# Windowed routed attention, convolutional feed-forward, banded attention and expert mixture over images

A Trainium2 kernel in raw Bass, and a series of changes to it. Each change is traced through the code, then its result is given.

The kernel runs eight images through routed window attention with a 5x5 depthwise convolution, a convolutional feed-forward layer, a second attention and a mixture of eight experts. Each engine has its own program. In the steady loop, `stages_b_to_d` works on image `n` while the convolution and window attention of `n + 1` and the projections of `n + 2` are interleaved with it. Matmul results go through two rings of PSUM slots, two in `psA` and three in `psB`; `a_ready` and `b_ready` count filled slots, `a_free` and `b_free` count drained ones, and `turn` gives the count that each entry waits for. Several SBUF buffers hold different data in turn, such as `KV` and `PRODUCTS`, or `w("fc2")` and `LEPE_DIAG[0]`. All ordering between engines is by counting semaphores, with most thresholds computed from the image number.

## The inputs

The reference program's inputs, by name, type and shape:

~~~text
x: float32 [8, 128, 32, 32]
L0_conv_wq: float32 [128, 128]
L0_conv_gq: float32 [128]
L0_conv_bq: float32 [128]
L0_conv_wkv: float32 [256, 128]
L0_conv_gkv: float32 [256]
L0_conv_bkv: float32 [256]
L0_conv_w_lepe: float32 [128, 1, 5, 5]
L0_conv_b_lepe: float32 [128]
L0_conv_w_fc1: float32 [512, 128]
L0_conv_g_fc1: float32 [512]
L0_conv_b_fc1: float32 [512]
L0_conv_w_dw: float32 [512, 1, 3, 3]
L0_conv_b_dw: float32 [512]
L0_conv_w_fc2: float32 [128, 512]
L0_conv_g_fc2: float32 [128]
L0_conv_b_fc2: float32 [128]
L1_attn_Wq: float32 [128, 128]
L1_attn_bq: float32 [128]
L1_attn_Wk: float32 [128, 128]
L1_attn_bk: float32 [128]
L1_attn_Wv: float32 [128, 128]
L1_attn_bv: float32 [128]
L1_attn_Wo: float32 [128, 128]
L1_attn_bo: float32 [128]
L1_ffn_router_w: float32 [8, 128]
L1_ffn_w1: float32 [8, 128, 128]
L1_ffn_b1: float32 [8, 128]
L1_ffn_w2: float32 [8, 128, 128]
L1_ffn_b2: float32 [8, 128]
~~~

## The kernel

This version passes the check below. Parts that the changes do not touch are left out, as marked.

~~~python
from contextlib import ExitStack
import concourse.bass as bass
from concourse import mybir
F32 = mybir.dt.float32
F32R = mybir.dt.float32r
U32 = mybir.dt.uint32
ALU = mybir.AluOpType
ACT = mybir.ActivationFunctionType
AX = mybir.AxisListType
IMAGES, C, SIDE = 8, 128, 32
TOK = SIDE * SIDE
HALF = TOK // 2
WIN_SIDE = SIDE // 2
WINS = WIN_SIDE * WIN_SIDE
WTILES = WINS // 128
PX = 4
SLOTS = 4
KEYS = SLOTS * PX
HEADS_A, CH_A = 8, 16
SCALE_A = float(C) ** -0.5
LSIDE = SIDE + 4
TAPS5 = 25
GROUPS = 4
MSIDE = SIDE + 2
QUADS = GROUPS * 4
PAIRS = GROUPS // 2
TAPS3 = 9
DIAGONALS = QUADS * 3
WEIGHT_DMAS = 2 + 4 * (3 + 1) + 4 * (1 + PAIRS)
HEADS_C, CH_C = 4, 32
TT = TOK // 128
UNITS = TT * HEADS_C
AHEAD = 3
P_BUFFERS = AHEAD
PROJECTED = 21
TURNED_BUFFERS = 2 * HEADS_C
LN_EPS = 1e-5
TABLES = 6
EXPERTS = 8
BAND = 2 * TOK - 128
SECTIONS = [("wqkv", 384), ("qkv_bias", 384), ("fc1", 512), ("fc2", 512), ("attn_q", 384), ("attn_k", 384),
# ... lines 42 to 47 left out
COLUMN = {}
# ... lines 49 to 52 left out
PACKED = _at
# ... lines 54 to 60 left out
    def slot(self, name):
        return self.place[name][0]
    def turn(self, name, n):
        s, k = self.place[name]
        return n * self.uses[s] + k + 1
# ... lines 66 to 72 left out
    def slot(self, name):
        return self.place[name]
    def turn(self, name, m):
        s = self.place[name]
        if isinstance(m, int):
            before = self.emitted[:self.emitted.index((name, m)) + 1]
            return sum(self.place[other] == s for other, _ in before)
        on_slot = [other for other in self.body if self.place[other] == s]
        first = sum(self.place[other] == s for other, _ in self.first)
        return (m - self.ahead(name)) * len(on_slot) + first + on_slot.index(name) + 1
ROUTED = ["windows", "logits"] + [("qkv", t, p) for t in range(WTILES) for p in range(PX)] + [("v", 0), ("v", 1)]
LEPE = [("lepe", b) for b in range(2)]
RING_A = ImageRing([(name, 0) for name in ROUTED],
# ... lines 86 to 88 left out
    def __init__(self, entries, early, slots):
        super().__init__(entries, slots)
        self.entries, self.early = entries, early
    def turn(self, name, n):
        s, k = self.place[name]
        on_slot = [other for other in self.early if self.place[other][0] == s]
        if name in self.early:
            if isinstance(n, int) and n == 0:
                return on_slot.index(name) + 1
            n = n - 1
        turn = n * self.uses[s] + k + 1 + len(on_slot)
        if isinstance(n, int) and n == IMAGES - 1:
            turn -= sum(self.entries.index(other) < self.entries.index(name) for other in on_slot)
        return turn
NEXT_IMAGE = 4
# ... lines 104 to 126 left out
        if e in (NEXT_IMAGE, NEXT_IMAGE + 1):
            order.append(("fc1", e - NEXT_IMAGE))
    return order
ORDER_B = main_order()
RING_B = EarlyRing(ORDER_B, [("fc1", 0), ("fc1", 1)], 3)
PROJECTIONS_AFTER = {"router": [(0, 0)], "combine": [(0, 1), (0, 2)], ("hidden", 1): [(0, 3), (1, 0)],
                     "start completed": [(1, 1), (1, 2)], ("expert", 0): [(1, 3)]}
LEPE_PASSES = 2
LEPE_GROUPS = [(a, tap) for a in range(LEPE_PASSES) for tap in range(TAPS5 + 1)]
LEPE_BEFORE = {("dw", 0, 0): 12, ("dw", 1, 0): 8, "fc2": 10, ("centred", 0, 0): 6, ("var", 0, 0): 5, ("rstd", 0, 0): 6, "v": 5}
LEPE_DMAS = 16
VALUE_STEPS = 5 * PX
LINKS_A1 = 20
LINKS_A2 = 14
EARLY_STEPS = 8
LATE_STEPS = 2
LINKS_B = 67 - 4 - TT
def hybrid_layers(nc, x, x_by_window, packed, gains, out, table):
    with ExitStack() as ctx:
        def sb(name, shape, dt=F32):
            return ctx.enter_context(nc.sbuf_tensor(name, shape, dt))
        def sem(name):
            return ctx.enter_context(nc.semaphore(name))
        W = sb("W", [128, PACKED])
        def w(name, a=0, b=None):
            at, width = COLUMN[name]
            return W[:, at + a:at + (width if b is None else b)]
        def col(name, i=0):
            return w(name, i, i + 1)
        X = sb("X", [128, TOK])
        Q = sb("Q", [128, WTILES, PX, C])
        KV = sb("KV", [128, WTILES, PX, 2 * C])
        V_PAD = sb("V_PAD", [128, LSIDE, LSIDE])
        KVSEL = sb("KVSEL", [128, WTILES, KEYS, 2 * C])
        PROD = sb("PROD", [128, KEYS * C])
        S = [sb("S", [128, PX, KEYS, HEADS_A])[:],
             KVSEL[:, 0, :, 0:PX * HEADS_A].rearrange("p k (q h) -> p q k h", q=PX)]
        SUMS = sb("SUMS", [128, WTILES, 2, PX * HEADS_A])
        TOP = sb("TOP", [128, WTILES, 8])
        CHOSEN = sb("CHOSEN", [128, WTILES, 8], U32)
        XLEPE = sb("XLEPE", [128, TOK])
        X_SUM4, QWIN, KWIN = (PROD[:, i * WINS:(i + 1) * WINS] for i in range(3))
        PRODUCTS = [KV[:, i].rearrange("p x c -> p (x c)") for i in range(2)]
        IMAGE_0_PROD = KV[:].rearrange("p t x c -> p (t x c)")
        TAPS = PROD[:, 512:512 + GROUPS * TAPS3].rearrange("p (g dx dy) -> p g dx dy", g=GROUPS, dx=3)
        DW_STAGE = PROD[:, 576:576 + QUADS].rearrange("p (q g) -> p q g", q=4)
        FC1_STAGE = PROD[:, 1024:1024 + 128 * GROUPS].rearrange("p (g q c) -> p g q c", g=GROUPS, q=4)
        XR = sb("XR", [128, TOK])
        DIAG = sb("DIAG", [128, GROUPS * TAPS3, 32])
        early_taps = COLUMN["fc2"][1] // 32
        LEPE_DIAG = [w("fc2").rearrange("p (k c) -> p k c", c=32),
                     sb("LEPE_DIAG", [128, TAPS5 - early_taps, 32])[:]]
        FC2 = sb("FC2", [128, PAIRS * 4, C])
        FC1_COLS = sb("FC1_COLS", [128, 2 * GROUPS])
        DW_COLS = sb("DW_COLS", [128, 4, PAIRS])
        STACKED = sb("STACKED", [128, 2 * HEADS_C * TOK])
        QS = STACKED[:, 0:HEADS_C * TOK].rearrange("p (h n) -> p h n", h=HEADS_C)
        KS = STACKED[:, HEADS_C * TOK:2 * HEADS_C * TOK].rearrange("p (h n) -> p h n", h=HEADS_C)
        H1_PAD = sb("H1_PAD", [128, 2, MSIDE, MSIDE])
        STD = sb("STD", [128, 2, TT // 2])
        PT = sb("PT", [128, TURNED_BUFFERS, TT, 128])
        H2 = PT[:, 0:GROUPS].rearrange("p g t q -> p (g t q)").rearrange("p (a q n) -> p a q n", a=PAIRS, q=4)
        TN = sb("TN", [128, TOK])
        SQ = sb("SQ", [128, TOK])
        ATT = SQ
        V = sb("V", [128, TT, C])
        P = sb("P", [128, P_BUFFERS, TOK])
        HG = P
        LEPE_OUT = P[:, 2]
        UNUSED = sb("UNUSED", [128, 1])
        NEGMAX = sb("NEGMAX", [128, P_BUFFERS, 2])
        L = sb("L", [128, TT, HEADS_C])
        RT = TN[:, HALF + 2 * C:HALF + 3 * C]
        ACC = PT[:, GROUPS]
        spare = PT[:, GROUPS + 1].rearrange("p t q -> p (t q)")
        PROBS, BEST, BEST_AT, COMB, PICK = (
            spare[:, i * TT * EXPERTS:(i + k) * TT * EXPERTS] for i, k in ((0, 1), (1, 1), (2, 1), (3, 1), (4, 2)))
        PROBS, BEST, BEST_AT, COMB = (v.rearrange("p (t e) -> p t e", t=TT) for v in (PROBS, BEST, BEST_AT, COMB))
        BEST_AT = BEST_AT.bitcast(U32)
        PICK = PICK.rearrange("p (k t e) -> p k t e", k=2, t=TT)
        RSTAT = spare[:, 6 * TT * EXPERTS:6 * TT * EXPERTS + 4 * TT].rearrange("p (i t) -> p i t", i=4)
        BEST_ATF, BEST_W = (spare[:, at:at + 2 * TT].rearrange("p (t k) -> p t k", t=TT)
                            for at in (7 * TT * EXPERTS, 8 * TT * EXPERTS))
        COMB_T = PT[0:EXPERTS, GROUPS - 1].rearrange("p t q -> p (t q)")
        psA = [ctx.enter_context(nc.psum_tensor(f"psA{i}", [128, HALF], F32)) for i in range(2)]
        psB = [ctx.enter_context(nc.psum_tensor(f"psB{i}", [128, 2 * HALF], F32)) for i in range(3)]
# ... lines 213 to 217 left out
        a_free = [sem(f"a_free{i}") for i in range(2)]
        b_ready = [sem(f"b_ready{i}") for i in range(3)]
        b_free = [sem(f"b_free{i}") for i in range(3)]
        xsum_ready, kv_ready, table_in = sem("xsum_ready"), sem("kv_ready"), sem("table_in")
        v_ready, diag_ready, win_ready, chosen_ready = sem("v_ready"), sem("diag_ready"), sem("win_ready"), sem("chosen_ready")
        kvsel_in = [sem(f"kvsel_in{t}") for t in range(WTILES)]
        products_ready, products_summed = sem("products_ready"), sem("products_summed")
        s_ready, e_ready, attended_ready = sem("s_ready"), sem("e_ready"), sem("attended_ready")
        pv_done, value_step, sums_ready = sem("pv_done"), sem("value_step"), sem("sums_ready")
        lepe_half_done, lepe_copied, lepe_in, x1_ready = sem("lepe_half_done"), sem("lepe_copied"), sem("lepe_in"), sem("x1_ready")
        h1_ready, h2_ready, x2_ready = sem("h1_ready"), sem("h2_ready"), sem("x2_ready")
        centred_ready, square_ready, std_ready, rstd_ready, norm_ready = (
            sem("centred_ready"), sem("square_ready"), sem("std_ready"), sem("rstd_ready"), sem("norm_ready"))
        table_loaded = sem("table_loaded")
        high_ready, qk_ready, vt_ready = sem("high_ready"), sem("qk_ready"), sem("vt_ready")
        scaled_ready, p_ready = sem("scaled_ready"), sem("p_ready")
        rx_ready, att_ready = sem("rx_ready"), sem("att_ready")
        sum_ready, rsub_ready, rexp_ready = sem("sum_ready"), sem("rsub_ready"), sem("rexp_ready")
        comb_ready, combt_ready = sem("comb_ready"), sem("combt_ready")
# ... lines 237 to 242 left out
        def pooled_before(m, t):
            return 0 if isinstance(m, int) and m == 0 else WTILES * m - 1 + t
        def products_before(m, t):
            return 2 * PX * pooled_before(m, t)
        def fence(engine):
            engine.sem_inc(fences[engine.engine.name], 1)
        block = ctx.enter_context(nc.Block())
        @block.sync
        def _(sp):
            def load_x(m):
                sp.dma_start(X[:], x_by_window[bass.ds(m, 1)].rearrange("a c n -> (a c) n")).then_inc(x_in, 16)
            def load_raster(m):
                if not (isinstance(m, int) and m == 0):
                    sp.wait_ge(x1_ready, m)
                sp.dma_start(XLEPE[:], x[bass.ds(m, 1)].rearrange("a c n -> (a c) n")).then_inc(raster_in, 16)
            def x_is_free(m):
                for h in range(2):
                    sp.wait_ge(a_ready[RING_A.slot(("v", h))], RING_A.turn(("v", h), m - 1))
                sp.wait_ge(xsum_ready, m)
            def store_table(m):
                sp.wait_ge(kv_ready, m + 1)
                fence(sp)
                for t in range(WTILES):
                    if not (isinstance(m, int) and m == 0):
                        sp.wait_ge(kvsel_in[t], 16 * SLOTS * m)
                sp.dma_start(table_rows, KV[:].rearrange("p t x c -> p t (x c)")).then_inc(table_in, 16)
            def store_out(n):
                sp.wait_ge(out_ready, n + 1)
                sp.dma_start(out[bass.ds(n, 1)].rearrange("a (t p) c -> p (a t) c", p=128), ACC).then_inc(out_done, 16)
            def spread_lepe(m):
                sp.wait_ge(lepe_copied, 2 * (m + 1))
                for a in range(LEPE_PASSES):
                    for b in range(2):
                        r, at = 2 * a + b, HALF * b + 256 * a
                        for c in range(4):
                            sp.dma_start(XLEPE[32 * r:32 * r + 32, 256 * c:256 * c + 256],
                                         LEPE_OUT[32 * c:32 * c + 32, at:at + 256]).then_inc(lepe_in, 16)
            def image_traffic(n, second, first, after):
                if second is not None:
# ... lines 282 to 292 left out
            for q in range(4):
                rows = slice(32 * q, 32 * q + 32)
                for dx in range(3):
                    sp.dma_start(TAPS[rows, :, dx], gains[32 * dx:32 * dx + 32, 512:512 + DIAGONALS].rearrange(
                        "c (g q dy) -> q c g dy", g=GROUPS, q=4)[q]).then_inc(weights_in, 16)
                at = COLUMN["g_fc1"][0]
                sp.dma_start(FC1_COLS[rows], packed[:, at:at + 2 * GROUPS].rearrange("(c q) k -> q c k", q=4)[q]
# ... lines 300 to 327 left out
        def _(pe):
# ... lines 329 to 337 left out
            def a_project(m, t, p):
# ... lines 339 to 341 left out
                at = p * WINS + t * 128
                pe.matmul(ps[:, 0:384], X[:, at:at + 128], w("wqkv"), **whole).then_inc(done, 1)
            def a_values(m, h):
                ps, done = open_a(("v", h), m)
                pe.matmul(ps[:], w("wqkv", 256, 384), X[:, h * HALF:(h + 1) * HALF], **whole).then_inc(done, 1)
            def a_windows(m):
                pe.wait_ge(xsum_ready, m + 1)
                ps, done = open_a("windows", m)
                pe.matmul(ps[:, 0:WINS], w("wqkv", 0, 128), X_SUM4, **whole)
                pe.matmul(ps[:, WINS:2 * WINS], w("wqkv", 128, 256), X_SUM4, **whole).then_inc(done, 1)
            def a_logits(m):
                pe.wait_ge(win_ready, 2 * (m + 1))
                ps, done = open_a("logits", m)
                for t in range(WTILES):
                    mm = pe.matmul(ps[:, t * WINS:(t + 1) * WINS], QWIN[:, t * 128:(t + 1) * 128], KWIN, **whole)
                mm.then_inc(done, 1)
            def a_attended(m, t):
                image_0 = isinstance(m, int) and m == 0
                pe.wait_ge(attended_ready, WTILES if image_0 else WTILES * m + t + 1)
                ps, done = open_a(("attended", t), m)
                for p in range(PX):
                    mm = pe.transpose(ps[:, p * 128:(p + 1) * 128], Q[:, t, p, :], ident)
                mm.then_inc(done, 1)
            def lepe_taps(m, groups):
                for a, tap in groups:
                    if (a, tap) == LEPE_GROUPS[0]:
                        pe.wait_ge(diag_ready, 8)
                        pe.wait_ge(v_ready, PX * (m + 1))
                        for b in range(2):
                            pe.wait_ge(a_free[b], RING_A.turn(("lepe", b), m))
                        fence(pe)
                    if (a, tap) == (1, 0):
                        pe.wait_ge(lepe_half_done, 2 * (m + 1))
                        fence(pe)
                    if (a, tap) == (0, TAPS5):
                        pe.wait_ge(raster_in, 16 * (m + 1))
                        fence(pe)
                    dy, dx = divmod(tap, 5)
                    for c in range(4):
                        for b in range(2):
                            rows = slice(64 * a + 32 * b, 64 * a + 32 * b + 32)
                            if tap < TAPS5:
                                late, k = divmod(tap, early_taps)
                                weights = LEPE_DIAG[late][rows, k, :]
                                values = V_PAD[rows, 8 * c + dy:8 * c + dy + 8, dx:dx + SIDE]
                            else:
                                weights, values = ident[rows, rows], XLEPE[rows, 256 * c:256 * c + 256]
                            mm = pe.matmul(psA[b][32 * c:32 * c + 32, 256 * a:256 * a + 256], weights, values,
                                           start=tap == 0, stop=tap == TAPS5)
                            if (a, tap) == (0, TAPS5) and c == 3:
                                mm.then_inc(lepe_half_done, 1)
                            if (a, tap) == LEPE_GROUPS[-1] and c == 3:
                                mm.then_inc(a_ready[b], 1)
            def a_first_half(m):
                a_windows(m)
                a_logits(m)
                for t in range(WTILES):
                    for p in range(PX):
                        a_project(m, t, p)
                for h in range(2):
                    a_values(m, h)
            def emit(name, n):
# ... lines 404 to 406 left out
                if kind == "fc1" and i == 0:
                    pe.wait_ge(x1_ready, n + 1)
                if kind == "dw":
                    pe.wait_ge(h1_ready, GROUPS * n + 2 * i + 2)
# ... lines 411 to 435 left out
                elif kind == "dw":
# ... lines 437 to 441 left out
                    for tap in range(TAPS3):
                        dx, dy = divmod(tap, 3)
                        for q in range(4):
# ... lines 445 to 450 left out
                            if tap == TAPS3 - 1 and q == 1:
                                mm.then_inc(b_ready[low], 1)
                elif kind == "fc2":
                    for k in range(4 * PAIRS):
# ... lines 455 to 497 left out
                elif kind == "expert":
                    for t in range(TT):
                        mm = pe.matmul(ps[:, t * 128:(t + 1) * 128], HG[:, i % 2, t * 128:(t + 1) * 128],
                                       w("w2", 128 * i, 128 * i + 128), **whole)
                mm.then_inc(b_ready[s], 1)
            def start_completed(n):
                s = RING_B.slot("start")
                pe.wait_ge(combt_ready, n + 1)
                for t in range(TT):
                    cols = slice(t * 128, (t + 1) * 128)
                    mm = pe.matmul(psB[s][:, cols], COMB_T[:, cols], w("b2")[0:EXPERTS], start=False,
                                   stop=t % (TT // 2) == TT // 2 - 1)
                mm.then_inc(b_ready[s], 1)
            def times_values(c, part, n):
                s = RING_A.slot(("pv", c))
                if part == 0:
                    if c == 0:
                        pe.wait_ge(vt_ready, n + 1)
                    last = HEADS_C * (c + 1) - 1
                    for u in range(last + 1 - AHEAD, last + 1) if c == TT - 1 else [last]:
                        slot = RING_B.slot(("turned", u))
                        pe.wait_ge(b_free[slot], RING_B.turn(("turned", u), n) + 1)
                    pe.wait_ge(a_free[s], RING_A.turn(("pv", c), n))
                for t in range(part * TT // HEADS_C, (part + 1) * TT // HEADS_C):
                    for h in range(HEADS_C):
                        rows = slice(CH_C * h, CH_C * (h + 1))
                        pe.matmul(psA[s][rows, 0:128], V[:, t, rows], PT[:, (HEADS_C * c + h) % TURNED_BUFFERS, t, :],
                                  start=t == 0, stop=t == TT - 1)
                if part == HEADS_C - 1:
                    pe.wait_ge(rx_ready, TT * n + c + 1)
                    for h in range(HEADS_C):
                        mm = pe.matmul(psA[s][CH_C * h:CH_C * (h + 1), 128:256], L[:, c, h:h + 1].broadcast_to([128, CH_C]),
                                       ident, **whole)
                    mm.then_inc(a_ready[s], 1)
            def behind(u, n):
                c, part = divmod(u, HEADS_C)
                if c > 0:
                    times_values(c - 1, part, n)
            def stages_b_to_d(n, second, first):
                groups = list(LEPE_GROUPS)
                for name in ORDER_B:
                    if second is not None:
                        count = LEPE_BEFORE.get(name, 0)
                        lepe_taps(second, groups[:count])
                        groups = groups[count:]
                    if name not in RING_B.early:
                        emit(name, n)
                    elif second is not None:
                        emit(name, second)
                    if name[0] == "scores" and name[1] >= AHEAD:
                        behind(name[1] - AHEAD, n)
                    if name[0] == "turned" and name[1] + AHEAD >= UNITS:
                        behind(name[1], n)
                    if name == ("turned", UNITS - 1):
                        for part in range(HEADS_C):
                            times_values(TT - 1, part, n)
                    if second is not None and name in (("var", 1, 0), ("wo", 1)):
                        a_attended(second, int(name[0] == "wo"))
                    if first is not None:
                        for t, p in PROJECTIONS_AFTER.get(name, []):
                            a_project(first, t, p)
                        if name == ("centred", 1, 1):
                            a_windows(first)
                        if name == ("var", 1, 1):
                            a_logits(first)
                        if name == ("hidden", 3):
                            for h in range(2):
                                a_values(first, h)
                    if name == ("hidden", 1):
                        start_completed(n)
                        if first is not None:
                            for t, p in PROJECTIONS_AFTER["start completed"]:
                                a_project(first, t, p)
            pe.wait_ge(weights_in, 16 * WEIGHT_DMAS)
            pe.wait_ge(ready, 3)
            a_first_half(0)
            lepe_taps(0, LEPE_GROUPS)
# ... lines 575 to 577 left out
                emit(name, 0)
            a_first_half(1)
            with pe.Fori(0, IMAGES - 2) as n:
                stages_b_to_d(n, n + 1, n + 2)
            stages_b_to_d(IMAGES - 2, IMAGES - 1, None)
            stages_b_to_d(IMAGES - 1, None, None)
        @block.scalar
        def _(act):
            def a_values(m):
                for hy in range(2):
                    s = RING_A.slot(("v", hy))
                    act.wait_ge(a_ready[s], RING_A.turn(("v", hy), m))
                    for wx in range(2):
                        act.activation(V_PAD[:, 2 + hy:2 + hy + SIDE:2, 2 + wx:2 + wx + SIDE:2],
                                       psA[s][:, wx * WINS:(wx + 1) * WINS].rearrange("c (j i) -> c j i", i=WIN_SIDE),
                                       ACT.Identity, bias=col("bv_a")).then_inc(v_ready, 1)
                    act.wait_ge(v_ready, PX * m + 2 * hy + 2)
                    act.sem_inc(a_free[s], 1)
            def a_windows(m):
# ... lines 597 to 603 left out
            def lepe_copy(m):
                if not (isinstance(m, int) and m == 0):
                    act.wait_ge(lepe_in, 16 * LEPE_DMAS * m)
                for b in range(2):
                    act.wait_ge(a_ready[b], RING_A.turn(("lepe", b), m))
                    act.activation(LEPE_OUT[:, HALF * b:HALF * b + HALF], psA[b][:], ACT.Copy).then_inc(lepe_copied, 1)
                    act.wait_ge(lepe_copied, 2 * m + b + 1)
                    act.sem_inc(a_free[b], 1)
            def a_exp(t, m):
                act.wait_ge(s_ready, WTILES * m + t + 1)
                act.activation(S[t], S[t], ACT.Exp, scale=SCALE_A).then_inc(e_ready, 1)
# ... lines 615 to 622 left out
            def fc1(g, n):
                if g >= 2:
                    done = ("dw", 0, 1)
                    act.wait_ge(b_ready[RING_B.slot(done)], RING_B.turn(done, n))
                evacuate(("fc1", g), n, h1_ready, lambda ps: act.activation(
                    H1_PAD[:, g % 2, 1:1 + SIDE, 1:1 + SIDE], ps[:].rearrange("c (y x) -> c y x", y=SIDE),
                    ACT.Identity, bias=FC1_COLS[:, GROUPS + g:GROUPS + g + 1], scale=FC1_COLS[:, g:g + 1]))
            def dw(pair, x, n):
                evacuate(("dw", pair, x), n, h2_ready, *(lambda ps, h=h: act.activation(
                    H2[:, pair, 2 * x + h, :], ps[:, h * HALF:(h + 1) * HALF], ACT.Relu,
                    bias=DW_COLS[:, 2 * x + h, pair:pair + 1]) for h in range(2)))
            def centred(i, half, n):
                s = RING_B.slot(("centred", i, half))
                turn = RING_B.turn(("centred", i, half), n)
# ... lines 637 to 643 left out
            def deviation(i, half, n):
                evacuate(("var", i, half), n, std_ready, lambda ps: act.activation(
                    STD[:, half], ps[:, 0:TT // 2], ACT.Sqrt, bias=col("eps")))
            def load_table(function, turn, n):
                act.wait_ge(table_loaded, TABLES * n + turn + 1)
                act.activation(UNUSED[:], w("mean_w", 0, 1), function).then_inc(table_loaded, 1)
# ... lines 650 to 662 left out
            def stages_b_to_d(n, second, first):
                dw(0, 0, n)
                fc1(2, n)
                dw(0, 1, n)
                fc1(3, n)
                if second is not None:
                    a_exp(0, second)
                dw(1, 0, n)
                dw(1, 1, n)
                load_table(ACT.Sqrt, 0, n)
                for half in range(2):
                    centred(0, half, n)
                for half in range(2):
                    deviation(0, half, n)
                load_table(ACT.Exp, 1, n)
                if second is not None:
                    lepe_copy(second)
                    a_exp(1, second)
                for h in range(HEADS_C):
                    if h == 3:
                        exp(0, n)
                    for kind, stacked in (("q", QS), ("k", KS)):
                        if h == 3 and kind == "k":
                            turned(0, n)
                        s = RING_B.slot((kind, h))
                        act.wait_ge(b_ready[s], RING_B.turn((kind, h), n))
                        act.activation(stacked[0:96, h].bitcast(F32R), psB[s][0:96, :], ACT.Identity,
                                       bias=col(f"b{kind}_c", h)[0:96]).then_inc(high_ready, 1)
                exp(1, n)
                for u in range(1, UNITS):
                    if u + 1 < UNITS:
                        exp(u + 1, n)
                    turned(u, n)
                    if u == PROJECTED + 3:
                        centred(1, 0, n)
                load_table(ACT.Sqrt, 2, n)
                deviation(1, 0, n)
                if first is not None:
                    a_windows(first)
                centred(1, 1, n)
                deviation(1, 1, n)
                load_table(ACT.Exp, 3, n)
                act.wait_ge(rsub_ready, n + 1)
                act.activation(PROBS, PROBS, ACT.Exp).then_inc(rexp_ready, 1)
                load_table(ACT.Gelu, 4, n)
                def gelu(e):
                    evacuate(("hidden", e), n, hg_ready, lambda ps: act.activation(
                        HG[:, e % 2, :], ps[:], ACT.Gelu, bias=col("b1", e)))
                gelu(0)
                evacuate("combine", n, combt_ready, lambda ps: act.activation(COMB_T[:], ps[0:EXPERTS, :], ACT.Copy))
                gelu(1)
                evacuate("start", n, acc_ready, lambda ps: act.activation(
                    ACC.rearrange("p t c -> p (t c)"), ps[:], ACT.Copy))
                for e in range(2, EXPERTS):
                    gelu(e)
                    if first is not None and e == 3:
                        a_values(first)
                    if second is not None and e - 2 in (NEXT_IMAGE, NEXT_IMAGE + 1):
                        fc1(e - 2 - NEXT_IMAGE, second)
                load_table(ACT.Exp, 5, n)
            act.wait_ge(weights_in, 16 * WEIGHT_DMAS)
            act.wait_ge(ready, 3)
            a_windows(0)
            a_values(0)
# ... lines 727 to 738 left out
        def _(dve):
            class Chain:
                def __init__(self, counter, per_image):
                    self.counter, self.per_image = counter, per_image
                def at_image(self, n, done=0):
                    self.base, self.k = n * self.per_image, done
                def mark(self, ins):
                    self.k += 1
                    ins.then_inc(self.counter, 1)
                def settle(self):
                    if self.k:
                        dve.wait_ge(self.counter, self.base + self.k)
# ... lines 751 to 753 left out
                def check(self):
                    assert self.k == self.per_image, (self.counter, self.k)
            first_chain, chain_b = Chain(dve_a1, LINKS_A1), Chain(dve_b, LINKS_B)
            image_0_chain, later_chain = Chain(dve_a2_image_0, LINKS_A2 + 4 * PX), Chain(dve_a2, LINKS_A2)
            def second_chain(m):
                return image_0_chain if isinstance(m, int) and m == 0 else later_chain
            def first_half(m):
                chain = first_chain
                def sums():
                    chain.at_image(m)
                    dve.wait_ge(x_in, 16 * (m + 1))
                    if not (isinstance(m, int) and m == 0):
                        dve.wait_ge(attended_ready, WTILES * m)
                    dve.tensor_reduce(X_SUM4, X[:].rearrange("c (p w) -> c w p", p=PX), AX.X,
                                      ALU.add).then_inc(xsum_ready, 1)
                def rows(t, p):
                    if t == 0 and p == 0 and not (isinstance(m, int) and m == 0):
                        dve.wait_ge(table_in, 16 * m)
                    s = RING_A.slot(("qkv", t, p))
                    dve.wait_ge(a_ready[s], RING_A.turn(("qkv", t, p), m))
                    bias = w("qkv_bias")
                    chain.mark(dve.tensor_tensor(Q[:, t, p, :], psA[s][:, 0:128], bias[:, 0:128], ALU.add))
                    chain.mark(dve.tensor_tensor(KV[:, t, p, :], psA[s][:, 128:384], bias[:, 128:384], ALU.add))
                    chain.settle()
                    dve.sem_inc(a_free[s], 1)
                    if t == WTILES - 1 and p == PX - 1:
                        dve.sem_inc(kv_ready, 1)
                        chain.check()
# ... lines 782 to 795 left out
            def second_half(m):
# ... lines 797 to 808 left out
                def sum_products(t, i):
# ... lines 810 to 812 left out
                    dve.tensor_reduce(S[t][:, q, keys, :], PRODUCTS[i % 2].rearrange("p (k h c) -> p k h c", h=HEADS_A, c=CH_A),
                                      AX.X, ALU.add).then_inc(products_summed, 1)
                def less_maximum(t):
                    top, by_head = SUMS[:, t, 0, :], S[t].rearrange("p q k h -> p q h k")
# ... lines 817 to 822 left out
                    dve.tensor_tensor(S[t], S[t], top.rearrange("p (q h) -> p q h", q=PX).unsqueeze(2)
                                      .broadcast_to([128, PX, KEYS, HEADS_A]), ALU.subtract).then_inc(s_ready, 1)
                def sum_keys(t):
                    dve.wait_ge(e_ready, WTILES * m + t + 1)
# ... lines 827 to 836 left out
                def attend(t, q):
# ... lines 838 to 840 left out
                    if q == PX - 1:
# ... lines 842 to 844 left out
                        dve.tensor_tensor(heads, heads, SUMS[:, t, 1, :].unsqueeze(2)
                                          .broadcast_to([128, PX * HEADS_A, CH_A]), ALU.mult).then_inc(attended_ready, 1)
                def key_steps(t):
                    if not (alone and t == 1):
# ... lines 849 to 851 left out
                def value_steps(t):
                    return [step for q in range(PX)
                            for step in (lambda t=t, q=q: multiply_values(t, q), lambda t=t, q=q: attend(t, q))]
                second_keys = key_steps(1)
                steps = key_steps(0) + [lambda: less_maximum(0)] + second_keys[:4] + [lambda: sum_keys(0)]
                steps += second_keys[4:] + [lambda: less_maximum(1), lambda: sum_keys(1)]
                return steps + (value_steps(1) if alone else [])
            def window_residual(m, t):
                if t == 0:
                    dve.wait_ge(lepe_in, 16 * LEPE_DMAS * (m + 1))
                dims = dict(j=WIN_SIDE, hy=2, i=WIN_SIDE, wx=2)
                s = RING_A.slot(("attended", t))
                dve.wait_ge(a_ready[s], RING_A.turn(("attended", t), m))
                for p in range(PX):
                    hy, wx = divmod(p, 2)
                    place = XLEPE[:].rearrange("c (j hy i wx) -> c hy j i wx", **dims)[:, hy, 8 * t:8 * t + 8, :, wx]
                    second_chain(m).mark(dve.scalar_tensor_tensor(
                        out=place, in0=psA[s][:, p * 128:(p + 1) * 128].rearrange("c (j i) -> c j i", j=8),
                        scalar=col("b_lepe"), in1=place, op0=ALU.add, op1=ALU.add))
                second_chain(m).settle()
                dve.sem_inc(a_free[s], 1)
            def to_stream(m):
                if not (isinstance(m, int) and m == 0):
                    s = RING_B.slot("start")
                    dve.wait_ge(b_ready[s], RING_B.turn("start", m - 1))
                dve.tensor_copy(XR[:], XLEPE[:]).then_inc(x1_ready, 1)
                second_chain(m).check()
            def stages_b_to_d(n, second, first):
# ... lines 880 to 894 left out
                def columns(half):
                    return slice(half * HALF, (half + 1) * HALF)
# ... lines 897 to 911 left out
                def scale_scores(u):
                    ps, free = arrived(("scores", u))
                    b = u % P_BUFFERS
                    if u == 2 and second is not None:
                        dve.wait_ge(lepe_in, 16 * LEPE_DMAS * (second + 1))
                    at = TOK - 128 - 128 * (u // HEADS_C)
                    fence(dve)
                    dve.tensor_tensor_reduce(P[:, b, :], ps[:], w("band", at, at + TOK), 1.0, -3.0e38,
                                             ALU.mult, ALU.max, NEGMAX[:, b, 0:1]).then_inc(free, 1)
                    negate_maximum(u)
                def negate_maximum(u):
                    s, b = RING_B.slot(("scores", u)), u % P_BUFFERS
                    dve.wait_ge(b_free[s], RING_B.turn(("scores", u), n) + 1)
                    dve.tensor_scalar(NEGMAX[:, b, 1:2], NEGMAX[:, b, 0:1], -1.0, None,
                                      ALU.mult).then_inc(scaled_ready, 1)
                def normaliser(c):
                    dve.wait_ge(p_ready, UNITS * n + HEADS_C * (c + 1))
# ... lines 929 to 1050 left out
            for q in range(4):
                rows, shape = slice(32 * q, 32 * q + 32), [32, GROUPS * TAPS3, 32]
                last = dve.tensor_tensor(DIAG[rows], ident[rows, rows].unsqueeze(1).broadcast_to(shape),
                                         taps[rows].unsqueeze(2).broadcast_to(shape), ALU.mult)
            last.then_inc(ready, 1)
            dve.wait_ge(ready, 3)
            image_0_chain.at_image(0)
            for step in first_half(0) + second_half(0):
# ... lines 1059 to 1069 left out
        def _(pool):
            def gathers(m, t):
                if t == 0:
                    pool.wait_ge(chosen_ready, m + 1)
                    pool.wait_ge(table_in, 16 * (m + 1))
                    if not (isinstance(m, int) and m == 0):
                        pool.wait_ge(pv_done, 1)
                    fence(pool)
                for s in range(SLOTS):
                    pool.indirect_dma_start(
                        KVSEL[:, t, PX * s:PX * (s + 1), :].rearrange("p x c -> p (x c)"), None, table,
                        bass.IndirectOffsetOnAxis(ap=CHOSEN[:, t, s:s + 1], axis=0)).then_inc(kvsel_in[t], 16)
            def key_product(m, t, i):
                if i == 0:
                    pool.wait_ge(kvsel_in[t], 16 * SLOTS * (m + 1))
                if t == 1 or i > 1:
                    pool.wait_ge(products_summed, products_before(m, t) + i - 1)
                q, half = divmod(i, 2)
                keys = slice(half * KEYS // 2, (half + 1) * KEYS // 2)
                pool.tensor_tensor(PRODUCTS[i % 2].rearrange("p (k c) -> p k c", c=C), KVSEL[:, t, keys, 0:C],
                                   Q[:, t, q, :].unsqueeze(1).broadcast_to([128, KEYS // 2, C]), ALU.mult
                                   ).then_inc(products_ready, 1)
            def values(m, t):
                done = VALUE_STEPS * pooled_before(m, t)
                pool.wait_ge(e_ready, WTILES * m + t + 1)
                for q in range(PX):
                    fence(pool)
                    pool.tensor_tensor(PROD[:].rearrange("p (k h c) -> p k h c", k=KEYS, h=HEADS_A),
                                       KVSEL[:, t, :, C:2 * C].rearrange("p k (h c) -> p k h c", h=HEADS_A),
                                       S[t][:, q].unsqueeze(3).broadcast_to([128, KEYS, HEADS_A, CH_A]),
                                       ALU.mult).then_inc(value_step, 1)
                    done = done + 1
                    pool.wait_ge(value_step, done)
                    for keys in (8, 4, 2, 1):
                        into = PROD[:, 0:keys * C] if keys > 1 else Q[:, t, q, :]
                        pool.tensor_tensor(into, PROD[:, 0:keys * C], PROD[:, keys * C:2 * keys * C], ALU.add
                                           ).then_inc(value_step, 1)
                        done = done + 1
                        pool.wait_ge(value_step, done)
                pool.wait_ge(sums_ready, WTILES * m + t + 1)
                heads = Q[:, t].rearrange("p q (h c) -> p (q h) c", h=HEADS_A)
                pool.tensor_tensor(heads, heads, SUMS[:, t, 1, :].unsqueeze(2).broadcast_to([128, PX * HEADS_A, CH_A]),
                                   ALU.mult).then_inc(attended_ready, 1)
            pool.memset(V_PAD[:], 0.0).then_inc(ready, 1)
            pool.memset(H1_PAD[:], 0.0).then_inc(ready, 1)
            for s in range(2):
                pool.sem_inc(a_free[s], 1)
            for s in range(3):
                pool.sem_inc(b_free[s], 1)
            pool.sem_inc(out_done, 16)
            pool.sem_inc(table_loaded, 1)
            pool.wait_ge(weights_in, 16 * WEIGHT_DMAS)
            pool.wait_ge(ready, 3)
            for q in range(4):
                rows = slice(32 * q, 32 * q + 32)
                for late, taps in enumerate((slice(0, early_taps), slice(early_taps, TAPS5))):
                    shape = [32, taps.stop - taps.start, 32]
                    pool.tensor_tensor(LEPE_DIAG[late][rows], ident[rows, rows].unsqueeze(1).broadcast_to(shape),
                                       w("lepe_w")[rows, taps].unsqueeze(2).broadcast_to(shape), ALU.mult
                                       ).then_inc(diag_ready, 1)
                    pool.wait_ge(diag_ready, 2 * q + late + 1)
            def window_stage(m):
                for t in range(WTILES):
                    gathers(m, t)
                for t in range(WTILES):
                    for i in range(2 * PX):
                        key_product(m, t, i)
                for t in range(WTILES):
                    values(m, t)
            for t in range(WTILES):
                gathers(0, t)
            for i in range(2 * PX):
                key_product(0, 0, i)
            values(0, 0)
            window_stage(1)
            with pool.Fori(0, IMAGES - 2) as n:
                window_stage(n + 2)
def kernel(**inputs):
    import numpy as np
# ... lines 1149 to 1152 left out
    def cols(v):
        return v.reshape(-1, 128).T
    def everywhere(v):
        return np.broadcast_to(v.reshape(1, -1), (128, v.size))
    L0 = {k[8:]: v for k, v in a.items() if k.startswith("L0_conv_")}
    L1 = {k[3:]: v for k, v in a.items() if k.startswith("L1_")}
    def thrice(m):
        rows = m.shape[0]
        return np.broadcast_to(m.reshape(rows, HEADS_C, 1, CH_C), (rows, HEADS_C, 3, CH_C)).reshape(rows, -1)
    def by_quarter(m):
        return m.transpose(0, 2, 1, 3).reshape(GROUPS, 128, -1)
# ... lines 1164 to 1166 left out
    eye[:96] = np.tile(np.eye(32, dtype=f32), (3, 1))
# ... lines 1168 to 1171 left out
    parts = {
# ... lines 1173 to 1195 left out
        "iota": np.broadcast_to(np.tile(np.arange(EXPERTS, dtype=f32), TT), (128, TT * EXPERTS)),
# ... lines 1197 to 1210 left out
    args = [nc.dram_tensor(k, v.shape, F32, kind="ExternalInput").ap() for k, v in arrays.items()]
    out = nc.dram_tensor("out_dram", (IMAGES, TOK, C), F32, kind="ExternalOutput").ap()
    table = nc.dram_tensor("window_table", (WINS, PX * 2 * C), F32).ap()
# ... lines 1214 to 1218 left out
~~~

## The check

Each version is built for the chip and then run in the instruction-level simulator with its race detector on. The run must end, and the outputs must be finite and agree with the reference within bounds. A version can fail by a data race (a PSUM bank conflict among them), a semaphore race, a deadlock, NaN or inf, wrong values, a read of memory that it has not written, or a refusal by the build. The simulator fills memory that was never written with NaN and refuses most reads of bytes that still belong to an earlier tile.

## Change 1, to the kernel above

~~~diff
--- before.py
+++ after.py
@@ -133,7 +133,9 @@
                      "start completed": [(1, 1), (1, 2)], ("expert", 0): [(1, 3)]}
 LEPE_PASSES = 2
 LEPE_GROUPS = [(a, tap) for a in range(LEPE_PASSES) for tap in range(TAPS5 + 1)]
-LEPE_BEFORE = {("dw", 0, 0): 12, ("dw", 1, 0): 8, "fc2": 10, ("centred", 0, 0): 6, ("var", 0, 0): 5, ("rstd", 0, 0): 6, "v": 5}
+POOL_TAPS = 10
+SHARED_GROUPS = [(a, tap) for a, tap in LEPE_GROUPS if not TAPS5 - POOL_TAPS <= tap < TAPS5]
+LEPE_BEFORE = {("dw", 0, 0): 6, ("dw", 1, 0): 6, "fc2": 6, ("centred", 0, 0): 5, ("var", 0, 0): 3, ("rstd", 0, 0): 3, "v": 3}
 LEPE_DMAS = 16
 VALUE_STEPS = 5 * PX
 LINKS_A1 = 20
@@ -167,6 +169,7 @@
         XLEPE = sb("XLEPE", [128, TOK])
         X_SUM4, QWIN, KWIN = (PROD[:, i * WINS:(i + 1) * WINS] for i in range(3))
         PRODUCTS = [KV[:, i].rearrange("p x c -> p (x c)") for i in range(2)]
+        TAP = KV[:, 0].rearrange("p x c -> p (x c)")
         IMAGE_0_PROD = KV[:].rearrange("p t x c -> p (t x c)")
         TAPS = PROD[:, 512:512 + GROUPS * TAPS3].rearrange("p (g dx dy) -> p g dx dy", g=GROUPS, dx=3)
         DW_STAGE = PROD[:, 576:576 + QUADS].rearrange("p (q g) -> p q g", q=4)
@@ -224,6 +227,7 @@
         products_ready, products_summed = sem("products_ready"), sem("products_summed")
         s_ready, e_ready, attended_ready = sem("s_ready"), sem("e_ready"), sem("attended_ready")
         pv_done, value_step, sums_ready = sem("pv_done"), sem("value_step"), sem("sums_ready")
+        tap_ready, lepe_done = sem("tap_ready"), sem("lepe_done")
         lepe_half_done, lepe_copied, lepe_in, x1_ready = sem("lepe_half_done"), sem("lepe_copied"), sem("lepe_in"), sem("x1_ready")
         h1_ready, h2_ready, x2_ready = sem("h1_ready"), sem("h2_ready"), sem("x2_ready")
         centred_ready, square_ready, std_ready, rstd_ready, norm_ready = (
@@ -534,7 +538,7 @@
                 if c > 0:
                     times_values(c - 1, part, n)
             def stages_b_to_d(n, second, first):
-                groups = list(LEPE_GROUPS)
+                groups = list(SHARED_GROUPS)
                 for name in ORDER_B:
                     if second is not None:
                         count = LEPE_BEFORE.get(name, 0)
@@ -769,6 +773,8 @@
                 def rows(t, p):
                     if t == 0 and p == 0 and not (isinstance(m, int) and m == 0):
                         dve.wait_ge(table_in, 16 * m)
+                        if not isinstance(m, int):
+                            dve.wait_ge(lepe_done, POOL_TAPS * (m - 1))
                     s = RING_A.slot(("qkv", t, p))
                     dve.wait_ge(a_ready[s], RING_A.turn(("qkv", t, p), m))
                     bias = w("qkv_bias")
@@ -859,6 +865,8 @@
             def window_residual(m, t):
                 if t == 0:
                     dve.wait_ge(lepe_in, 16 * LEPE_DMAS * (m + 1))
+                    if not (isinstance(m, int) and m == 0):
+                        dve.wait_ge(lepe_done, POOL_TAPS * m)
                 dims = dict(j=WIN_SIDE, hy=2, i=WIN_SIDE, wx=2)
                 s = RING_A.slot(("attended", t))
                 dve.wait_ge(a_ready[s], RING_A.turn(("attended", t), m))
@@ -1089,6 +1097,21 @@
                 pool.tensor_tensor(PRODUCTS[i % 2].rearrange("p (k c) -> p k c", c=C), KVSEL[:, t, keys, 0:C],
                                    Q[:, t, q, :].unsqueeze(1).broadcast_to([128, KEYS // 2, C]), ALU.mult
                                    ).then_inc(products_ready, 1)
+            def last_taps(m):
+                pool.wait_ge(lepe_in, 16 * LEPE_DMAS * (m + 1))
+                pool.wait_ge(v_ready, PX * (m + 1))
+                acc = XLEPE[:].rearrange("c (y x) -> c y x", y=SIDE)
+                product = TAP.rearrange("c (y x) -> c y x", y=SIDE)
+                for k in range(POOL_TAPS):
+                    tap = TAPS5 - POOL_TAPS + k
+                    dy, dx = divmod(tap, 5)
+                    done = POOL_TAPS * (m - 1) + k + 1
+                    fence(pool)
+                    pool.tensor_scalar(product, V_PAD[:, dy:dy + SIDE, dx:dx + SIDE], col("lepe_w", tap), 0.0,
+                                       ALU.mult, ALU.add).then_inc(tap_ready, 1)
+                    pool.wait_ge(tap_ready, done)
+                    pool.tensor_tensor(acc, acc, product, ALU.add).then_inc(lepe_done, 1)
+                    pool.wait_ge(lepe_done, done)
             def values(m, t):
                 done = VALUE_STEPS * pooled_before(m, t)
                 pool.wait_ge(e_ready, WTILES * m + t + 1)
@@ -1136,6 +1159,7 @@
                         key_product(m, t, i)
                 for t in range(WTILES):
                     values(m, t)
+                last_taps(m)
             for t in range(WTILES):
                 gathers(0, t)
             for i in range(2 * PX):
~~~

The change moves the last ten taps of the 5x5 convolution, for images from 1 on, from the tensor engine to `last_taps` on GpSimd, with `TAP` as scratch. Two things are to be checked: whether `V_PAD` keeps an image's values until `last_taps` has read them, and whether `TAP`, which shares bytes with `KV` and `PRODUCTS`, is free of other accesses while `last_taps` uses it.

`last_taps(m)` reads `V_PAD` ten times and brings `lepe_done` to `POOL_TAPS * m`, each add following its product through `tap_ready`. The next writer is the scalar engine's `a_values(m + 1)`, which waits on `a_ready` for the `v` entries. The tensor engine opens those after the eight `qkv` entries in the two `psA` slots, and `qkv` entries are freed by `dve.sem_inc(a_free[s], 1)` in `rows`. In the loop, `rows(0, 0)` of image m + 1 first waits for `lepe_done` of 10·m. The reads are finished before `V_PAD` changes.

`TAP` is `KV[:, 0]`, 4 × 256 = 1024 columns, the bytes of `PRODUCTS[0]`. Image m's `store_table` is over, because `gathers` waits for `table_in` of 16·(m + 1). The vector engine's sums of `PRODUCTS` precede `less_maximum(1)`, which needs all of `S[1]`; its `s_ready` leads to `e_ready`, on which `values(m, 1)` waits before `last_taps` begins. The next write to `KV` is `rows` of image m + 1, behind the same count of 10·m. `window_residual` also waits for that count, so `XLEPE` holds all taps.

Verdict: it passes the check.

Result: the version passed the check.

## Change 2, on top of change 1

~~~diff
--- before.py
+++ after.py
@@ -588,6 +588,8 @@
         @block.scalar
         def _(act):
             def a_values(m):
+                if not isinstance(m, int):
+                    act.wait_ge(lepe_done, POOL_TAPS * (m - 1))
                 for hy in range(2):
                     s = RING_A.slot(("v", hy))
                     act.wait_ge(a_ready[s], RING_A.turn(("v", hy), m))
@@ -865,8 +867,6 @@
             def window_residual(m, t):
                 if t == 0:
                     dve.wait_ge(lepe_in, 16 * LEPE_DMAS * (m + 1))
-                    if not (isinstance(m, int) and m == 0):
-                        dve.wait_ge(lepe_done, POOL_TAPS * m)
                 dims = dict(j=WIN_SIDE, hy=2, i=WIN_SIDE, wx=2)
                 s = RING_A.slot(("attended", t))
                 dve.wait_ge(a_ready[s], RING_A.turn(("attended", t), m))
~~~

The change adds a `lepe_done` wait to the scalar engine's `a_values` and removes the one in `window_residual`. Two things are to be checked: whether the in-place additions to `XLEPE` by `window_residual` and by `last_taps` are ordered against each other, and whether `to_stream` copies `XLEPE` only after all ten GpSimd taps of that image are in it.

`window_residual(m, t)` reads and writes `place`, a view of `XLEPE`, on the vector engine; `last_taps(m)` reads and writes all of `XLEPE` on GpSimd ten times. Both start after `lepe_in` of `16 * LEPE_DMAS * (m + 1)`, so that wait does not separate them. The vector engine's other wait is `a_ready` for `("attended", t)`. That transpose waits for `attended_ready`, which GpSimd raises at the end of `values`, ahead of `last_taps(m)` in `window_stage`.

For image 1, then, the vector engine is ordered after `values(1, 1)` at most, and after none of the twenty GpSimd instructions that follow. Its first `scalar_tensor_tensor` can read `XLEPE` while taps are being added, and either engine's sum can be overwritten by the other. This is a race on `XLEPE`.

The new wait in `a_values` holds back the scalar engine's write to `V_PAD` for the next image and orders nothing here. `to_stream` itself waits only for `start` before its copy; whatever else may order it, it stands behind `window_residual` in the same queue and is met later.

Verdict: it fails with a data race.

Result: the version failed with a data race.

~~~text
RaceCondition: Single-core race (core 0)
READ(XLEPE) without proper synchronization with prior op WRITE(XLEPE) which is Pool instruction #138, but this READ is only synchronized with Pool instructions through #118.
Prior Instruction I-9377 :  PL TensorTensor wait:S[tap_ready]>=10 out=[dt.float32@XLEPE_set:[[1024, 128], [1, 1024]]] in=[dt.float32@XLEPE_set:[[1024, 128], [1, 1024]], dt.float32@KV_set:[[2048, 128], [1, 1024]]] op=AluOpType.add  update:S[lepe_done]++1
[cut]
~~~

## Change 3, on top of change 1

~~~diff
--- before.py
+++ after.py
@@ -773,8 +773,6 @@
                 def rows(t, p):
                     if t == 0 and p == 0 and not (isinstance(m, int) and m == 0):
                         dve.wait_ge(table_in, 16 * m)
-                        if not isinstance(m, int):
-                            dve.wait_ge(lepe_done, POOL_TAPS * (m - 1))
                     s = RING_A.slot(("qkv", t, p))
                     dve.wait_ge(a_ready[s], RING_A.turn(("qkv", t, p), m))
                     bias = w("qkv_bias")
~~~

The change removes the vector engine's `lepe_done` wait from `rows`. Two things are to be checked: whether other waits keep `rows` from writing `KV` while `last_taps` of the previous image uses `TAP` in the same bytes, and whether the scalar engine's `a_values` is still ordered after the reads of `V_PAD` by `last_taps`.

`rows` of image m + 1 writes `KV` only after `a_ready` shows its `qkv` entry. The tensor engine issues these groups after `a_attended(second, 0)`, `a_windows(first)` and `a_logits(first)`. `psA` has two slots, and `windows` and `logits` must open both before the first `qkv` group, so `("attended", 0)` of image m has been drained by then. The line that drains it is `dve.sem_inc(a_free[s], 1)` in `window_residual(m, 0)`, which stands behind `dve.wait_ge(lepe_done, POOL_TAPS * m)`. `last_taps(m)` ends at exactly 10·m, after its tenth add has read `TAP`. The chain `lepe_done`, `a_free`, `a_ready` therefore puts `rows` after every use of `TAP`.

`a_values(m + 1)` on the scalar engine waits on `a_ready` for `("v", hy)`. The tensor engine issues those matmuls after the same `windows` and `logits` entries and all eight projections, so the same drain stands before them. A count of 10·m also means that all ten products have read `V_PAD`, since each add follows its product through `tap_ready`. The write to `V_PAD` comes after the last read.

Verdict: it passes the check.

Result: the version passed the check.

## Change 4, on top of change 1

~~~diff
--- before.py
+++ after.py
@@ -588,6 +588,8 @@
         @block.scalar
         def _(act):
             def a_values(m):
+                if not isinstance(m, int):
+                    act.wait_ge(lepe_done, POOL_TAPS * (m - 1))
                 for hy in range(2):
                     s = RING_A.slot(("v", hy))
                     act.wait_ge(a_ready[s], RING_A.turn(("v", hy), m))
~~~

The change makes the scalar engine's `a_values` wait on `lepe_done` for the previous image's GpSimd taps before it writes `V_PAD`. Two things are to be checked: whether `last_taps` can reach the awaited count without any work that the scalar engine issues after this wait, and whether `POOL_TAPS * (m - 1)` is the count at which the previous image's reads of `V_PAD` are finished.

In the loop `a_values` is called with `n + 2`, so the new wait asks for 10·(n + 1), what `last_taps(n + 1)` produces. Before that, GpSimd needs `e_ready` from `a_exp(0, second)` and `a_exp(1, second)`, and `lepe_in`, whose DMAs follow `lepe_copy(second)`. All three calls precede `a_values(first)` in the scalar program. `v_ready` for `second` comes from an earlier `a_values`.

The `a_ready` wait below the new one already implies the count: `a_ready` for `("v", hy)` needs matmuls issued after the `qkv` slots are freed by `rows`, and `rows(0, 0)` waits for `lepe_done` of the same 10·(n + 1). The scalar engine is held no longer than it was, so no new circle arises.

`last_taps(m)` sets `done` to `POOL_TAPS * (m - 1) + k + 1`, ending at 10·m for k = 9, and each add waits for `tap_ready` of its own product. For the next image the expression `POOL_TAPS * (m - 1)` equals that end value, so all ten reads of `V_PAD` are complete. Images 0 and 1 are integers and skip the wait; image 0 has no GpSimd taps.

Verdict: it passes the check.

Result: the version passed the check.
